# A change to a kernel

A Trainium2 kernel in raw Bass. Each change is traced through the code before it is run; then its result is given, and at the end why.

## The reference

~~~python
import numpy as np
import jax
import jax.numpy as jnp
def _softmax(x, axis=-1):
    return jax.nn.softmax(x, axis=axis)
def _gelu(x):
    return jax.nn.gelu(x, approximate=True)
def _silu(x):
    return jax.nn.silu(x)
def _sigmoid(x):
    return jax.nn.sigmoid(x)
def _layernorm(x, axis=-1, eps=1e-05):
    m = jnp.mean(x, axis=axis, keepdims=True)
    v = jnp.var(x, axis=axis, keepdims=True)
    return (x - m) / jnp.sqrt(v + eps)
def _scatter_add(tgt, idx, src, axis=0):
    return tgt.at[idx].add(src)
def _segment_sum(src, seg, n):
    return jax.ops.segment_sum(src, seg, n)
kernel_name = 'mk_adj_preln_d1_adj_r2_b4b1c4'
def setup_inputs(seed: int=0):
    np.random.seed(seed)
    _w = jnp.asarray
    def _rec_inputs():
        import jax
        import jax.numpy as jnp
        _gk = jax.random.key(seed)
        x = 7.22e-05 + 1 * jax.random.normal(jax.random.fold_in(_gk, 1), (8, 2048, 128), jnp.float32)
        _a = jax.random.bernoulli(jax.random.fold_in(_gk, 2), 0.00390625, (2048, 2048))
        _a = jnp.logical_or(_a, jnp.swapaxes(_a, -1, -2))
        _a = jnp.logical_or(_a, jnp.eye(2048, dtype=bool))
        _af = _a.astype(jnp.float32)
        _af = _af * jax.random.uniform(jax.random.fold_in(_gk, 3), (2048, 2048), jnp.float32, 0.05, 0.119748)
        adj = _af
        return (x, adj)
    x, adj = _rec_inputs()
    def _L0_gnn_setup():
        import jax, jax.numpy as jnp
        import numpy as np
        B, N, F_IN, F_OUT = (8, 2048, 128, 128)
        key = jax.random.key(seed)
        k1, k2, k3 = jax.random.split(key, 3)
        H = jax.random.normal(k1, (B, N, F_IN), dtype=jnp.float32)
        W = jax.random.normal(k2, (F_IN, F_OUT), dtype=jnp.float32) * (1.0 / np.sqrt(F_IN))
        A = jax.random.normal(k3, (N, N), dtype=jnp.float32) * (1.414 * np.sqrt(2.0 / (N + N)))
        return {'H': H, 'W': W, 'A': A}
    _L0_gnn_all = _L0_gnn_setup()
    _L0_gnn_in = {k: v for k, v in _L0_gnn_all.items() if k in ('W',)}
    del _L0_gnn_all
    return {'x': x, 'adj': adj, 'L0_gnn_W': _L0_gnn_in['W']}
def reference(x, adj, L0_gnn_W):
    import jax
    import jax.numpy as jnp
    def _L0_gnn_ref(H, W, A):
        import jax, jax.numpy as jnp
        import numpy as np
        B, N, F_IN, F_OUT = (8, 2048, 128, 128)
        HW = jnp.einsum('bnf,fo->bno', H, W)
        A_norm = jax.nn.relu((A + A.T) * 0.5)
        D = jnp.sum(A_norm, axis=1)
        D_safe = jnp.where(D > 0, D, 1.0)
        d_inv_sqrt = jnp.where(D > 0, D_safe ** (-0.5), 0.0)
        DAD = d_inv_sqrt[:, None] * A_norm * d_inv_sqrt[None, :]
        L_norm = jnp.eye(N, dtype=H.dtype) - DAD
        out = jnp.einsum('nm,bmo->bno', L_norm, HW)
        return jax.nn.relu(out)
    h = jnp.maximum(_layernorm(x, axis=-1), 0.0)
    x = x + _L0_gnn_ref(h, L0_gnn_W, adj)
    return x
_drawn_inputs = setup_inputs
def setup_inputs(seed=0):
    import zlib
    import numpy as np
    out = dict(_drawn_inputs(seed))
    spreads = {}
    factors = {}
    for name, (base, spread) in spreads.items():
        noise = np.random.default_rng([zlib.crc32(name.encode()), seed]).standard_normal(out[name].shape)
        drawn = base * np.exp(spread * noise) if base else spread * noise
        out[name] = jnp.asarray(drawn.astype(out[name].dtype))
    for name, factor in factors.items():
        out[name] = (out[name] * factor).astype(out[name].dtype)
    return out
~~~

## The kernel

This version passes the check below.

~~~python
from contextlib import ExitStack
import concourse.bass as bass
from concourse import mybir
ALU = mybir.AluOpType
ACT = mybir.ActivationFunctionType
F32 = mybir.dt.float32
F16 = mybir.dt.float16
P = 128
LN_EPS = 1e-5
LO_UP = 2048.0
G_UP = 512.0
def gnn_kernel(nc: bass.Bass, x: bass.AP, adj: bass.AP, W: bass.AP, out: bass.AP):
    B, N, F = x.shape
    NB = N // P
    CW = 512
    BPC = CW // P
    NCH = N // CW
    ROWS, COLS, XLN, DIAG = 4, 2, 5, 3
    HALF = NB // 2
    assert F == P and B % 2 == 0 and NB % BPC == 0
    row_at, col_at, at = [], [], 0
    for s in range(ROWS):
        row_at.append(at)
        at += (NB - s) * P
    for s in range(COLS):
        col_at.append(at)
        at += (NB - 1 - s) * P
    STAGE = at
    def blocks_of(first):
        return [(j, min(BPC, NB - j)) for j in range(first, NB, BPC)]
    t_before = [sum(len(blocks_of(s)) for s in range(k)) for k in range(NB + 1)]
    f_before = [sum(len(blocks_of(s + 1)) for s in range(k)) for k in range(NB + 1)]
    with ExitStack() as ctx:
        def sb(name, shape, dt):
            return ctx.enter_context(nc.sbuf_tensor(name, shape, dt))
        def psum(name, shape, dt):
            return ctx.enter_context(nc.psum_tensor(name, shape, dt))
        def sem(name):
            return ctx.enter_context(nc.semaphore(name))
        mat = sb("mat", [P, NB, 2, N], F16)
        stage = sb("stage", [P, STAGE], F32)
        xln = sb("xln", [P, XLN, 2, F], F32)
        g = sb("g", [P, 2, NB, 3, F], F16)
        diag = sb("diag", [P, DIAG, P], F32)
        norm2 = sb("norm2", [P, 2, F], F32)
        w_sb = sb("w_sb", [F, F], F32)
        ident = sb("ident", [P, P], F32)
        ident16 = sb("ident16", [P, P], F16)
        ones_hi = sb("ones_hi", [P, 1], F16)
        ones_lo = sb("ones_lo", [P, 1], F16)
        minus_half = sb("minus_half", [P, NB], F32)
        colacc = sb("colacc", [P, NB], F32)
        rowacc = sb("rowacc", [P, NB], F32)
        deg = sb("deg", [P, NB], F32)
        stats2 = sb("stats2", [P, NB, 2, 6], F32)
        mv2 = sb("mv2", [P, NB, 2, 2], F32)
        pre3 = sb("pre3", [P, NB, 3], F32)
        inv3 = sb("inv3", [P, NB, 3], F32)
        negmean2 = sb("negmean2", [P, NB, 2], F32)
        gain2 = sb("gain2", [P, NB, 2], F32)
        y_in = sb("y_in", [P, NB], F32)
        y_out = sb("y_out", [P, NB], F32)
        stats = sb("stats", [P, NB, 6], F32)
        mv = sb("mv", [P, NB, 2], F32)
        veps = sb("veps", [P, NB], F32)
        rstd = sb("rstd", [P, NB], F32)
        gain = sb("gain", [P, NB], F32)
        xs = stage[:, 0:2 * NB * F].rearrange("p (b t f) -> p b t f", b=2, t=NB)
        at = 2 * NB * F
        norm = stage[:, at:at + NB * F].rearrange("p (t f) -> p t f", t=NB)
        at += NB * F
        u_sb = stage[:, at:at + 2 * CW].rearrange("p (s n) -> p s n", s=2)
        at += 2 * CW
        o_sb = stage[:, at:at + 2 * CW].rearrange("p (s t f) -> p s t f", s=2, f=F)
        acc = psum("acc", [P, NCH, CW], F32)
        tp = psum("tp", [P, 2, CW], F32)
        ft = psum("ft", [P, 2, BPC, 2, P], F16)
        ident_zero = sem("ident_zero")
        ident_done = sem("ident_done")
        ident16_done = sem("ident16_done")
        consts_done = sem("consts_done")
        w_here = sem("w_here")
        row_here = [sem(f"row_here{s}") for s in range(ROWS)]
        col_here = [sem(f"col_here{s}") for s in range(COLS)]
        xln_here = [sem(f"xln_here{s}") for s in range(XLN)]
        piece_here = [sem(f"piece_here{i}") for i in range(NCH)]
        adjT_ready = sem("adjT_ready")
        sum_done = sem("sum_done")
        relu_done = sem("relu_done")
        hi_done = sem("hi_done")
        lo_done = sem("lo_done")
        colsum_ready = sem("colsum_ready")
        colacc_done = sem("colacc_done")
        deg_done = sem("deg_done")
        stats2_done = sem("stats2_done")
        mv2_done = sem("mv2_done")
        pre3_done = sem("pre3_done")
        inv3_done = sem("inv3_done")
        gain2_done = sem("gain2_done")
        negmean2_done = sem("negmean2_done")
        norm2_done = sem("norm2_done")
        ghi2_done = sem("ghi2_done")
        glo2_done = sem("glo2_done")
        gneg2_done = sem("gneg2_done")
        diag_copied = sem("diag_copied")
        diag_done = sem("diag_done")
        diag_hi_done = sem("diag_hi_done")
        shell_done = sem("shell_done")
        matT_ready = sem("matT_ready")
        matT_stored = sem("matT_stored")
        y_done = sem("y_done")
        x_here = [sem(f"x_here{s}") for s in range(2)]
        acc_ready = sem("acc_ready")
        u_ready = sem("u_ready")
        uw_ready = sem("uw_ready")
        relu_out_done = sem("relu_out_done")
        add_done = sem("add_done")
        stored = [sem(f"stored{s}") for s in range(2)]
        stats_done = sem("stats_done")
        mv_done = sem("mv_done")
        veps_done = sem("veps_done")
        rstd_done = sem("rstd_done")
        gain_done = sem("gain_done")
        norm_done = sem("norm_done")
        ghi_done = sem("ghi_done")
        glo_done = sem("glo_done")
        gneg_done = sem("gneg_done")
        x_blocks = x.rearrange("b (t p) f -> b p t f", p=P)
        out_blocks = out.rearrange("b (t p) f -> b p t f", p=P)
        def row_part(k, j, n):
            o = row_at[k % ROWS] + (j - k) * P
            return stage[:, o:o + n * P]
        def col_part(k, j):
            o = col_at[k % COLS] + (j - k - 1) * P
            return stage[:, o:o + P]
        def row_loads(k):
            return k // ROWS + (k % ROWS != 0)
        def col_loads(k):
            return k // COLS + (k % COLS != 0)
        beside = [[("T", s, i) for s in ({0: [2], 1: [3, 4]}.get(k, [k + 3])) if s < NB
                   for i in range(len(blocks_of(s)))] for k in range(NB)]
        uses = [("T", s, i) for s in range(2) for i in range(len(blocks_of(s)))]
        uses.append(("C", 0, 0))
        for k in range(NB):
            uses += beside[k]
            if k + 2 < NB:
                uses.append(("C", k + 1, 0))
        use_of = {u: n for n, u in enumerate(uses)}
        def tp_free(pe, n):
            if n >= 2:
                kind, k, i = uses[n - 2]
                if kind == "T":
                    pe.wait_ge(sum_done, t_before[k] + i + 1)
                else:
                    pe.wait_ge(colacc_done, k + 1)
        block = ctx.enter_context(nc.Block())
        @block.sync
        def _(sp):
            def load_shell(k):
                if k >= ROWS:
                    sp.wait_ge(lo_done, k - ROWS + 1)
                    sp.wait_ge(diag_copied, k - ROWS + 1)
                sp.dma_start(row_part(k, k, NB - k), adj[k * P:(k + 1) * P, k * P:N]).then_inc(row_here[k % ROWS], 16)
                if k + 1 < NB:
                    if k >= COLS:
                        sp.wait_ge(adjT_ready, t_before[k - COLS + 1])
                    dst = stage[:, col_at[k % COLS]:col_at[k % COLS] + (NB - 1 - k) * P]
                    sp.dma_start(dst.rearrange("p (j c) -> p j c", c=P),
                                 adj[(k + 1) * P:N, k * P:(k + 1) * P].rearrange("(j p) c -> p j c", p=P)
                                 ).then_inc(col_here[k % COLS], 16)
                load_xln(k)
            def load_xln(k):
                if k >= XLN:
                    sp.wait_ge(norm2_done, 2 * (k - XLN + 1))
                sp.dma_start(xln[:, k % XLN], x[0:2, k * P:(k + 1) * P, :].rearrange("b p f -> p b f")
                             ).then_inc(xln_here[k % XLN], 16)
            for i, (j, n) in enumerate(blocks_of(0)):
                sp.dma_start(row_part(0, j, n), adj[0:P, j * P:(j + n) * P]).then_inc(piece_here[i], 16)
                jc, nc_ = (1, n - 1) if j == 0 else (j, n)
                dst = stage[:, col_at[0] + (jc - 1) * P:col_at[0] + (jc - 1 + nc_) * P]
                sp.dma_start(dst.rearrange("p (j c) -> p j c", c=P),
                             adj[jc * P:(jc + nc_) * P, 0:P].rearrange("(j p) c -> p j c", p=P)
                             ).then_inc(piece_here[i], 16)
                if i == 0:
                    load_xln(0)
            for k in range(1, NB):
                load_shell(k)
                if k == 1:
                    sp.dma_start(w_sb[:, :], W).then_inc(w_here, 16)
            def load_x(b, par):
                for h in range(2):
                    ts = slice(h * HALF, (h + 1) * HALF)
                    sp.dma_start(xs[:, par, ts, :], x_blocks[b, :, ts, :]).then_inc(x_here[par], 16)
            sp.wait_ge(shell_done, NB)
            load_x(0, 0)
            load_x(1, 1)
            def store(b, j, par):
                sp.wait_ge(add_done, NCH * b + j + 1)
                sp.dma_start(out_blocks[b, :, j * BPC:(j + 1) * BPC, :], o_sb[:, par]).then_inc(stored[par], 16)
            for j in range(NCH):
                store(0, j, j % 2)
            with sp.Fori(0, B // 2 - 1) as i:
                for b, par in ((2 * i + 1, 1), (2 * i + 2, 0)):
                    sp.wait_ge(add_done, NCH * b)
                    load_x(b + 1, 1 - par)
                    for j in range(NCH):
                        store(b, j, j % 2)
            for j in range(NCH):
                store(B - 1, j, j % 2)
            for s in range(2):
                sp.wait_ge(stored[s], 16 * B * NCH // 2)
        @block.gpsimd
        def _(pool):
            nc.gpsimd.memset(ident[:, :], 0.0).then_inc(ident_zero, 1)
            pool.wait_ge(ident_zero, 1)
            nc.gpsimd.affine_select(out=ident[:, :], in_=ident[:, :], compare_op=ALU.not_equal, fill=1.0,
                                    base=0, pattern=[[-1, P]], channel_multiplier=1).then_inc(ident_done, 1)
            nc.gpsimd.memset(ones_hi[:, :], -LO_UP).then_inc(consts_done, 1)
            nc.gpsimd.memset(ones_lo[:, :], 1.0).then_inc(consts_done, 1)
            nc.gpsimd.memset(minus_half[:, :], -0.5).then_inc(consts_done, 1)
            nc.gpsimd.memset(colacc[:, 1:NB], 0.0).then_inc(consts_done, 1)
            pool.wait_ge(consts_done, 4)
            def copy_diag(k):
                pool.wait_ge(relu_done, k + 1)
                if k >= DIAG:
                    pool.wait_ge(shell_done, k - DIAG + 1)
                nc.gpsimd.tensor_scalar(diag[:, k % DIAG, :], row_part(k, k, 1), 1.0, 1.0, ALU.mult, ALU.mult
                                        ).then_inc(diag_copied, 1)
            def hi_half(k):
                if k + 1 < NB:
                    pool.wait_ge(relu_done, k + 1)
                    nc.gpsimd.tensor_scalar(mat[:, k, 0, (k + 1) * P:N], row_part(k, k + 1, NB - 1 - k),
                                            -1.0 / LO_UP, 1.0, ALU.mult, ALU.mult).then_inc(hi_done, 1)
            copy_diag(0)
            for k in range(NB):
                pool.wait_ge(mv2_done, k + 1)
                nc.gpsimd.tensor_scalar(pre3[:, k, 0:2], mv2[:, k, :, 1], LN_EPS, None, ALU.add
                                        ).then_inc(pre3_done, 1)
                nc.gpsimd.tensor_scalar(negmean2[:, k, :], mv2[:, k, :, 0], -1.0, 1.0, ALU.mult, ALU.mult
                                        ).then_inc(negmean2_done, 1)
                pool.wait_ge(relu_done, k + 1)
                if k >= 1:
                    pool.wait_ge(colacc_done, k)
                nc.gpsimd.tensor_tensor(deg[:, k:k + 1], rowacc[:, k:k + 1], colacc[:, k:k + 1], ALU.add
                                        ).then_inc(deg_done, 1)
                pool.wait_ge(deg_done, k + 1)
                nc.gpsimd.tensor_scalar(pre3[:, k, 2:3], deg[:, k:k + 1], 0.0, deg[:, k:k + 1], ALU.is_le, ALU.add
                                        ).then_inc(pre3_done, 1)
                pool.wait_ge(pre3_done, 2 * k + 2)
                nc.gpsimd.tensor_tensor(inv3[:, k, :], pre3[:, k, :], minus_half[:, 0:3], ALU.pow
                                        ).then_inc(inv3_done, 1)
                pool.wait_ge(inv3_done, k + 1)
                nc.gpsimd.tensor_scalar(gain2[:, k, :], inv3[:, k, 0:2], inv3[:, k, 2:3], G_UP, ALU.mult, ALU.mult
                                        ).then_inc(gain2_done, 1)
                pool.wait_ge(negmean2_done, k + 1)
                pool.wait_ge(gain2_done, k + 1)
                for b in range(2):
                    nc.gpsimd.tensor_scalar(norm2[:, b, :], xln[:, k % XLN, b, :], negmean2[:, k, b:b + 1],
                                            gain2[:, k, b:b + 1], ALU.add, ALU.mult).then_inc(norm2_done, 1)
                if k not in (0, 2):
                    hi_half(k + 1)
                pool.wait_ge(ghi2_done, k + 1)
                nc.gpsimd.tensor_scalar(g[:, :, k, 2, :], g[:, :, k, 0, :], -1.0 / LO_UP, 1.0, ALU.mult, ALU.mult
                                        ).then_inc(gneg2_done, 1)
                if k in (0, 2):
                    hi_half(k + 1)
                if k + 1 < NB:
                    copy_diag(k + 1)
                pool.wait_ge(glo2_done, k + 1)
            nc.gpsimd.tensor_scalar(y_in[:, :], inv3[:, :, 2], G_UP, 1.0, ALU.mult, ALU.mult).then_inc(y_done, 1)
            nc.gpsimd.tensor_scalar(y_out[:, :], inv3[:, :, 2], LO_UP / G_UP, 1.0, ALU.mult, ALU.mult
                                    ).then_inc(y_done, 1)
            pool.wait_ge(y_done, 2)
            def add_x(b, j, par):
                pool.wait_ge(relu_out_done, NCH * b + j + 1)
                o = o_sb[:, j % 2]
                nc.gpsimd.tensor_tensor(o, o, xs[:, par, j * BPC:(j + 1) * BPC, :], ALU.add).then_inc(add_done, 1)
            def gains(b):
                pool.wait_ge(mv_done, b - 1)
                nc.gpsimd.nop(nofuse=True)
                nc.gpsimd.tensor_scalar(veps[:, :], mv[:, :, 1], LN_EPS, None, ALU.add).then_inc(veps_done, 1)
                pool.wait_ge(veps_done, b - 1)
                nc.gpsimd.tensor_tensor(rstd[:, :], veps[:, :], minus_half[:, :], ALU.pow).then_inc(rstd_done, 1)
                pool.wait_ge(rstd_done, b - 1)
                nc.gpsimd.tensor_tensor(gain[:, :], rstd[:, :], y_in[:, :], ALU.mult).then_inc(gain_done, 1)
            def g_neg(b, h, par):
                pool.wait_ge(glo_done, 2 * (b - 2) + h + 1)
                nc.gpsimd.nop(nofuse=True)
                t = slice(h * HALF, (h + 1) * HALF)
                nc.gpsimd.tensor_scalar(g[:, par, t, 2, :], g[:, par, t, 0, :], -1.0 / LO_UP, 1.0,
                                        ALU.mult, ALU.mult).then_inc(gneg_done, 1)
            pool.wait_ge(x_here[0], 32)
            for j in range(NCH - 1):
                add_x(0, j, 0)
            with pool.Fori(0, B // 2 - 1) as i:
                for b, par in ((2 * i + 1, 1), (2 * i + 2, 0)):
                    add_x(b - 1, NCH - 1, 1 - par)
                    gains(b + 1)
                    pool.wait_ge(x_here[par], 32 * (i + 2 - par))
                    add_x(b, 0, par)
                    g_neg(b + 1, 0, 1 - par)
                    add_x(b, 1, par)
                    g_neg(b + 1, 1, 1 - par)
                    add_x(b, 2, par)
            add_x(B - 2, NCH - 1, 0)
            for j in range(NCH):
                add_x(B - 1, j, 1)
        @block.vector
        def _(dve):
            def sums(k, first=0, last=NCH):
                for i, (j, n) in list(enumerate(blocks_of(k)))[first:last]:
                    c = t_before[k] + i
                    if k == 0:
                        dve.wait_ge(piece_here[i], 32)
                    elif i == 0:
                        dve.wait_ge(row_here[k % ROWS], 16 * row_loads(k))
                    dve.wait_ge(adjT_ready, c + 1)
                    bank = use_of["T", k, i] % 2
                    nc.vector.tensor_tensor(row_part(k, j, n), row_part(k, j, n), tp[:, bank, 0:n * P], ALU.add
                                            ).then_inc(sum_done, 1)
            def add_colsums(k):
                if k == 0:
                    dve.wait_ge(consts_done, 4)
                dve.wait_ge(colsum_ready, k + 1)
                c = colacc[:, k + 1:NB]
                nc.vector.tensor_tensor(c, c, tp[:, use_of["C", k, 0] % 2, k + 1:NB], ALU.add).then_inc(colacc_done, 1)
            def statistics2(k):
                dve.wait_ge(xln_here[k % XLN], 16 * (k // XLN + 1))
                for b in range(2):
                    nc.vector.bn_stats(stats2[:, k, b, :], xln[:, k % XLN, b, :]).then_inc(stats2_done, 1)
                dve.wait_ge(stats2_done, 2 * k + 2)
                nc.vector.bn_aggr(mv2[:, k, 0, :], stats2[:, k, 0, :])
                nc.vector.bn_aggr(mv2[:, k, 1, :], stats2[:, k, 1, :]).then_inc(mv2_done, 1)
            def lo_half(k):
                if k + 1 < NB:
                    dve.wait_ge(hi_done, k + 1)
                    nc.vector.scalar_tensor_tensor(
                        out=mat[:, k, 1, (k + 1) * P:N], in0=mat[:, k, 0, (k + 1) * P:N], scalar=LO_UP,
                        in1=row_part(k, k + 1, NB - 1 - k), op0=ALU.mult, op1=ALU.add).then_inc(lo_done, 1)
            def diagonal(k):
                d = diag[:, k % DIAG, :]
                dve.wait_ge(pre3_done, 2 * k + 2)
                dve.wait_ge(diag_copied, k + 1)
                nc.vector.scalar_tensor_tensor(out=d, in0=ident[:, :], scalar=pre3[:, k, 2:3], in1=d,
                                               op0=ALU.mult, op1=ALU.subtract).then_inc(diag_done, 1)
            def finish_lo(k):
                dve.wait_ge(ghi2_done, k + 1)
                nc.vector.scalar_tensor_tensor(out=g[:, :, k, 1, :], in0=norm2[:, :, :], scalar=0.0,
                                               in1=g[:, :, k, 0, :], op0=ALU.max, op1=ALU.subtract
                                               ).then_inc(glo2_done, 1)
                dve.wait_ge(diag_hi_done, k + 1)
                nc.vector.scalar_tensor_tensor(
                    out=mat[:, k, 1, k * P:(k + 1) * P], in0=mat[:, k, 0, k * P:(k + 1) * P], scalar=LO_UP,
                    in1=diag[:, k % DIAG, :], op0=ALU.mult, op1=ALU.subtract).then_inc(shell_done, 1)
            dve.wait_ge(ident_done, 1)
            nc.vector.tensor_copy(ident16[:, :], ident[:, :]).then_inc(ident16_done, 1)
            statistics2(0)
            sums(0)
            lo_half(0)
            diagonal(0)
            finish_lo(0)
            sums(1)
            add_colsums(0)
            statistics2(1)
            sums(2)
            lo_half(1)
            diagonal(1)
            finish_lo(1)
            add_colsums(1)
            statistics2(2)
            sums(3, 0, 2)
            lo_half(2)
            diagonal(2)
            finish_lo(2)
            sums(3, 2)
            sums(4)
            statistics2(3)
            lo_half(3)
            for k in range(2, NB - 1):
                add_colsums(k)
                if k + 3 < NB:
                    sums(k + 3, 0, 1)
                if k + 2 < NB:
                    statistics2(k + 2)
                if k + 3 < NB:
                    sums(k + 3, 1, 2)
                diagonal(k + 1)
                if k + 3 < NB:
                    sums(k + 3, 2)
                finish_lo(k + 1)
                if k + 2 < NB:
                    lo_half(k + 2)
            def layernorm(b, b_index, par):
                dve.wait_ge(x_here[par], 32 * (b_index + 1))
                for t in range(NB):
                    i = nc.vector.bn_stats(stats[:, t, :], xs[:, par, t, :])
                i.then_inc(stats_done, 1)
                dve.wait_ge(stats_done, b - 1)
                nc.vector.nop(nofuse=True)
                for t in range(NB):
                    i = nc.vector.bn_aggr(mv[:, t, :], stats[:, t, :])
                i.then_inc(mv_done, 1)
                dve.wait_ge(gain_done, b - 1)
                for h in range(2):
                    for t in range(HALF):
                        tt = h * HALF + t
                        i = nc.vector.tensor_scalar(norm[:, tt, :], xs[:, par, tt, :], mv[:, tt, 0:1],
                                                    gain[:, tt:tt + 1], ALU.subtract, ALU.mult)
                    i.then_inc(norm_done, 1)
                    dve.wait_ge(ghi_done, 2 * (b - 2) + h + 1)
                    ts = slice(h * HALF, (h + 1) * HALF)
                    nc.vector.scalar_tensor_tensor(out=g[:, par, ts, 1, :], in0=norm[:, ts, :], scalar=0.0,
                                                   in1=g[:, par, ts, 0, :], op0=ALU.max, op1=ALU.subtract
                                                   ).then_inc(glo_done, 1)
            with dve.Fori(0, B // 2 - 1) as i:
                layernorm(2 * i + 2, i + 1, 0)
                layernorm(2 * i + 3, i + 1, 1)
        @block.scalar
        def _(act):
            def relu(k):
                if k == 0:
                    for h, total in ((0, rowacc), (1, colacc)):
                        act.wait_ge(sum_done, (h + 1) * NCH // 2)
                        r = row_part(0, h * HALF, HALF)
                        i = nc.scalar.activation(r, r, ACT.Relu, scale=0.5 * LO_UP, accum_out=total[:, 0:1])
                    i.then_inc(relu_done, 1)
                    return
                act.wait_ge(sum_done, t_before[k + 1])
                r = row_part(k, k, NB - k)
                nc.scalar.activation(r, r, ACT.Relu, scale=0.5 * LO_UP, accum_out=rowacc[:, k:k + 1]
                                     ).then_inc(relu_done, 1)
            def mirror(k, i):
                if i < len(blocks_of(k + 1)):
                    j, n = blocks_of(k + 1)[i]
                    c = f_before[k] + i
                    act.wait_ge(matT_ready, c + 1)
                    nc.scalar.activation(mat[:, j:j + n, :, k * P:(k + 1) * P], ft[:, c % 2, 0:n], ACT.Copy
                                         ).then_inc(matT_stored, 1)
            def finish(k):
                act.wait_ge(norm2_done, 2 * k + 2)
                nc.scalar.activation(g[:, :, k, 0, :], norm2[:, :, :], ACT.Relu).then_inc(ghi2_done, 1)
                act.wait_ge(diag_done, k + 1)
                nc.scalar.activation(mat[:, k, 0, k * P:(k + 1) * P], diag[:, k % DIAG, :], ACT.Copy,
                                     scale=1.0 / LO_UP).then_inc(diag_hi_done, 1)
            relu(0)
            act.wait_ge(relu_done, 1)
            nc.scalar.activation(mat[:, 0, 0, P:N], row_part(0, 1, NB - 1), ACT.Copy, scale=-1.0 / LO_UP
                                 ).then_inc(hi_done, 1)
            finish(0)
            relu(1)
            mirror(0, 0)
            mirror(0, 1)
            relu(2)
            finish(1)
            mirror(0, 2)
            mirror(0, 3)
            mirror(1, 0)
            mirror(1, 1)
            finish(2)
            relu(3)
            mirror(1, 2)
            mirror(1, 3)
            for k in range(2, NB):
                if k + 2 < NB:
                    relu(k + 2)
                mirror(k, 0)
                mirror(k, 1)
                if k + 1 < NB:
                    finish(k + 1)
                mirror(k, 2)
                mirror(k, 3)
            def u_copy(c, j):
                act.wait_ge(acc_ready, c + 1)
                nc.scalar.activation(u_sb[:, j % 2], acc[:, j, :], ACT.Copy).then_inc(u_ready, 1)
            def relu_out(c, j, first_users):
                act.wait_ge(uw_ready, c + 1)
                if first_users is not None:
                    act.wait_ge(stored[j % 2], 16 * first_users)
                for t in range(BPC):
                    i = nc.scalar.activation(o_sb[:, j % 2, t, :], tp[:, j % 2, t * P:(t + 1) * P], ACT.Relu,
                                             scale=y_out[:, j * BPC + t:j * BPC + t + 1])
                i.then_inc(relu_out_done, 1)
            act.wait_ge(y_done, 2)
            u_copy(0, 0)
            u_copy(1, 1)
            for j in range(2, NCH):
                act.wait_ge(uw_ready, j - 1)
                u_copy(j, j)
                relu_out(j - 2, j - 2, None)
            relu_out(NCH - 2, NCH - 2, 1)
            def g_hi(b, h, par):
                act.wait_ge(norm_done, 2 * (b - 2) + h + 1)
                ts = slice(h * HALF, (h + 1) * HALF)
                if h == 0:
                    act.wait_ge(acc_ready, NCH * (b - 1))
                nc.scalar.activation(g[:, par, ts, 0, :], norm[:, ts, :], ACT.Relu).then_inc(ghi_done, 1)
            def batch(b, par, ln):
                for j in range(NCH):
                    if ln and j >= NCH - 2:
                        g_hi(b + 1, j - (NCH - 2), 1 - par)
                    c = NCH * b + j
                    act.wait_ge(uw_ready, c - 1)
                    u_copy(c, j)
                    relu_out(c - 1, (j - 1) % NCH, 2 * b + (j - 1) // 2)
            with act.Fori(0, B // 2 - 1) as i:
                batch(2 * i + 1, 1, True)
                batch(2 * i + 2, 0, True)
            batch(B - 1, 1, False)
            relu_out(NCH * B - 1, NCH - 1, (NCH * B - 1) // 2)
        @block.tensor
        def _(pe):
            def adj_transposes(k, i, j, n):
                use = use_of["T", k, i]
                if k == 0:
                    pe.wait_ge(piece_here[i], 32)
                elif i == 0:
                    pe.wait_ge(row_here[k % ROWS], 16 * row_loads(k))
                    if k + 1 < NB:
                        pe.wait_ge(col_here[k % COLS], 16 * col_loads(k))
                tp_free(pe, use)
                for b in range(n):
                    src = row_part(k, k, 1) if j + b == k else col_part(k, j + b)
                    t = nc.tensor.transpose(tp[:, use % 2, b * P:(b + 1) * P], src, ident[:, :])
                t.then_inc(adjT_ready, 1)
            def mat_transposes(k, i, j, n):
                c = f_before[k] + i
                if c >= 2:
                    pe.wait_ge(matT_stored, c - 1)
                for b in range(n):
                    for h in range(2):
                        t = nc.tensor.transpose(ft[:, c % 2, b, h, :], mat[:, k, h, (j + b) * P:(j + b + 1) * P],
                                                ident16[:, :])
                t.then_inc(matT_ready, 1)
            def column_sums(k):
                pe.wait_ge(lo_done, k + 1)
                use = use_of["C", k, 0]
                tp_free(pe, use)
                for j in range(k + 1, NB):
                    for h, ones in ((0, ones_hi), (1, ones_lo)):
                        m = nc.tensor.matmul(tp[:, use % 2, j:j + 1], mat[:, k, h, j * P:(j + 1) * P], ones[:, :],
                                             start=(h == 0), stop=(h == 1))
                m.then_inc(colsum_ready, 1)
            def products(m, j, par):
                cols = slice(j * CW, (j + 1) * CW)
                nc.tensor.matmul(acc[:, j, :], g[:, par, m, 0, :], mat[:, m, 0, cols], start=(m == 0), stop=False)
                nc.tensor.matmul(acc[:, j, :], g[:, par, m, 1, :], mat[:, m, 0, cols], start=False, stop=False)
                return nc.tensor.matmul(acc[:, j, :], g[:, par, m, 2, :], mat[:, m, 1, cols],
                                        start=False, stop=(m == NB - 1))
            def times_w(c, j, ordinary):
                pe.wait_ge(u_ready, c + 1)
                if ordinary:
                    pe.wait_ge(relu_out_done, c - 1)
                for t in range(BPC):
                    i = nc.tensor.matmul(tp[:, j % 2, t * P:(t + 1) * P], u_sb[:, j % 2, t * P:(t + 1) * P],
                                         w_sb[:, :], start=True, stop=True)
                i.then_inc(uw_ready, 1)
            pe.wait_ge(ident_done, 1)
            pe.wait_ge(ident16_done, 1)
            pe.wait_ge(consts_done, 2)
            for k in range(2):
                for i, (j, n) in enumerate(blocks_of(k)):
                    adj_transposes(k, i, j, n)
            for k in range(NB):
                if k >= 1:
                    pe.wait_ge(matT_stored, f_before[k])
                pe.wait_ge(glo2_done, k + 1)
                pe.wait_ge(gneg2_done, k + 1)
                pe.wait_ge(shell_done, k + 1)
                each = -(-len(beside[k]) // NCH)
                mirror = blocks_of(k + 1)
                for j in range(NCH):
                    last = products(k, j, 0)
                    if k == NB - 1:
                        last.then_inc(acc_ready, 1)
                        if j == 1:
                            pe.wait_ge(w_here, 16)
                        if j >= 1:
                            times_w(j - 1, j - 1, j - 1 >= 2)
                    if k == 0 and j == 0:
                        column_sums(0)
                    for _, s, i in beside[k][j * each:(j + 1) * each]:
                        adj_transposes(s, i, *blocks_of(s)[i])
                    if j < len(mirror):
                        mat_transposes(k, j, *mirror[j])
                if k + 2 < NB:
                    column_sums(k + 1)
            def batch(b, par, waits_for_g=True):
                for j in range(NCH):
                    c = NCH * b + j
                    pe.wait_ge(u_ready, c - NCH + 1)
                    for m in range(NB):
                        if waits_for_g and j == 0 and m % HALF == 0:
                            pe.wait_ge(glo_done, 2 * (b - 2) + m // HALF + 1)
                            pe.wait_ge(gneg_done, 2 * (b - 2) + m // HALF + 1)
                        last = products(m, j, par)
                    last.then_inc(acc_ready, 1)
                    times_w(c - 1, (j - 1) % NCH, True)
            batch(1, 1, waits_for_g=False)
            with pe.Fori(1, B // 2) as i:
                batch(2 * i, 0)
                batch(2 * i + 1, 1)
            times_w(NCH * B - 1, NCH - 1, True)
_INS = ['x', 'adj', 'L0_gnn_W']
_OUTS = [((8, 2048, 128), 'float32')]
def kernel(**inputs):
    import numpy as _np
    import concourse.bacc as _bacc
    from concourse import mybir as _mybir
    from concourse.bass_utils import run_bass_kernel_spmd as _run
    nc = _bacc.Bacc("TRN2", target_bir_lowering=False, num_devices=1)
    arrays, args = {}, []
    for name in _INS:
        a = _np.ascontiguousarray(inputs[name])
        arrays[f"in_{name}_dram"] = a
        args.append(nc.dram_tensor(f"in_{name}_dram", a.shape, _mybir.dt.from_np(a.dtype), kind="ExternalInput").ap())
    for i, (shape, dtype) in enumerate(_OUTS):
        dt = _mybir.dt.from_np(_np.dtype(dtype))
        args.append(nc.dram_tensor(f"out_{i}_dram", shape, dt, kind="ExternalOutput").ap())
    gnn_kernel(nc, *args)
    r = _run(nc, [arrays], core_ids=[0])
    got = tuple(r.results[0][f"out_{i}_dram"] for i in range(len(_OUTS)))
    return got[0]
~~~

## The check

Each version is built for the chip and then run in the instruction-level simulator with its race detector on. The run must end, and the outputs must be finite and agree with the reference within bounds. A version can fail by a data race, a semaphore race, a deadlock, NaN or inf, wrong values, a read of memory that it has not written, or a refusal by the build. The simulator fills memory that was never written with NaN and refuses most reads of bytes that still belong to an earlier tile. The race detector takes semaphore waits and drains, with what follows from them, as order. Queue order serves between TensorE's matmuls and transposes, except in the row-tile case below; on another engine it does not order a compute instruction's write after an earlier compute instruction's read, whatever the distance. It also counts as data races, when nothing orders them, two engines on one PSUM bank and 32-partition quadrant, reads included; two matmuls from different row tiles of one tiling mode into one bank and quadrant; and two Pool instructions in which different Q7 cores both read or both write the same 16 partitions, the cores being counted from each operand's start partition. A wait on an engine's compute instruction covers its earlier compute instructions. Most reads of SBUF or PSUM bytes last written under another tensor's name are refused, padding included.

## Change 1, to the kernel above

~~~diff
--- before.py
+++ after.py
@@ -15,8 +15,9 @@
     CW = 512
     BPC = CW // P
     NCH = N // CW
-    ROWS, COLS, XLN, DIAG = 4, 2, 5, 3
+    ROWS, COLS, XLN, DIAG = 4, 2, 4, 3
     HALF = NB // 2
+    SHORT = 2
     assert F == P and B % 2 == 0 and NB % BPC == 0
     row_at, col_at, at = [], [], 0
     for s in range(ROWS):
@@ -42,7 +43,7 @@
         xln = sb("xln", [P, XLN, 2, F], F32)
         g = sb("g", [P, 2, NB, 3, F], F16)
         diag = sb("diag", [P, DIAG, P], F32)
-        norm2 = sb("norm2", [P, 2, F], F32)
+        norm2 = sb("norm2", [P, 2, 2, F], F32)
         w_sb = sb("w_sb", [F, F], F32)
         ident = sb("ident", [P, P], F32)
         ident16 = sb("ident16", [P, P], F16)
@@ -137,14 +138,25 @@
             return k // ROWS + (k % ROWS != 0)
         def col_loads(k):
             return k // COLS + (k % COLS != 0)
-        beside = [[("T", s, i) for s in ({0: [2], 1: [3, 4]}.get(k, [k + 3])) if s < NB
-                   for i in range(len(blocks_of(s)))] for k in range(NB)]
-        uses = [("T", s, i) for s in range(2) for i in range(len(blocks_of(s)))]
-        uses.append(("C", 0, 0))
-        for k in range(NB):
-            uses += beside[k]
-            if k + 2 < NB:
-                uses.append(("C", k + 1, 0))
+        def T(s, *chunks):
+            return [("T", s, i) for i in chunks if s < NB and i < len(blocks_of(s))]
+        def M(s, i):
+            return [("M", s, i)] if i < len(blocks_of(s + 1)) else []
+        def C(s):
+            return [("C", s, 0)] if s + 1 < NB else []
+        ahead = T(0, 0, 1, 2, 3) + T(1, 0, 1) + C(0)
+        beside = [
+            [T(1, 2), T(1, 3), T(2, 0, 1), M(0, 0) + T(2, 2) + M(0, 1) + T(2, 3)],
+            [C(1) + M(0, 2), M(0, 3) + M(1, 0), T(3, 0) + M(1, 1), T(3, 1) + M(1, 2)],
+            [C(2) + M(1, 3) + T(3, 2), M(2, 0) + T(3, 3), M(2, 1) + T(4, 0), M(2, 2) + T(4, 1)],
+            [C(3) + M(2, 3) + T(4, 2), M(3, 0) + T(5, 0), M(3, 1) + T(5, 1), T(5, 2) + M(3, 2)],
+            [C(4) + T(6, 0), M(4, 0) + T(6, 1), M(4, 1) + T(6, 2), C(5) + T(7, 0) + M(4, 2)],
+            [M(5, 0) + C(6) + T(7, 1), M(5, 1) + T(7, 2), M(5, 2) + T(8, 0), T(8, 1)],
+        ]
+        for k in range(len(beside), NB):
+            beside.append([M(k, 0) + C(k + 1) + T(k + 3, 0)] + [M(k, i) + T(k + 3, i) for i in range(1, NCH)])
+        in_order = ahead + [u for step in beside for part in step for u in part]
+        uses = [u for u in in_order if u[0] != "M"]
         use_of = {u: n for n, u in enumerate(uses)}
         def tp_free(pe, n):
             if n >= 2:
@@ -231,8 +243,7 @@
                     pool.wait_ge(relu_done, k + 1)
                     nc.gpsimd.tensor_scalar(mat[:, k, 0, (k + 1) * P:N], row_part(k, k + 1, NB - 1 - k),
                                             -1.0 / LO_UP, 1.0, ALU.mult, ALU.mult).then_inc(hi_done, 1)
-            copy_diag(0)
-            for k in range(NB):
+            def chain(k):
                 pool.wait_ge(mv2_done, k + 1)
                 nc.gpsimd.tensor_scalar(pre3[:, k, 0:2], mv2[:, k, :, 1], LN_EPS, None, ALU.add
                                         ).then_inc(pre3_done, 1)
@@ -254,19 +265,32 @@
                                         ).then_inc(gain2_done, 1)
                 pool.wait_ge(negmean2_done, k + 1)
                 pool.wait_ge(gain2_done, k + 1)
+                if k >= 2:
+                    pool.wait_ge(glo2_done, k - 1)
                 for b in range(2):
-                    nc.gpsimd.tensor_scalar(norm2[:, b, :], xln[:, k % XLN, b, :], negmean2[:, k, b:b + 1],
+                    nc.gpsimd.tensor_scalar(norm2[:, k % 2, b, :], xln[:, k % XLN, b, :], negmean2[:, k, b:b + 1],
                                             gain2[:, k, b:b + 1], ALU.add, ALU.mult).then_inc(norm2_done, 1)
-                if k not in (0, 2):
-                    hi_half(k + 1)
+            def g_neg2(k):
                 pool.wait_ge(ghi2_done, k + 1)
                 nc.gpsimd.tensor_scalar(g[:, :, k, 2, :], g[:, :, k, 0, :], -1.0 / LO_UP, 1.0, ALU.mult, ALU.mult
                                         ).then_inc(gneg2_done, 1)
-                if k in (0, 2):
-                    hi_half(k + 1)
+            copy_diag(0)
+            chain(0)
+            g_neg2(0)
+            copy_diag(1)
+            chain(1)
+            for k in range(NB):
                 if k + 1 < NB:
-                    copy_diag(k + 1)
-                pool.wait_ge(glo2_done, k + 1)
+                    g_neg2(k + 1)
+                if k + 2 < NB:
+                    if k < SHORT:
+                        copy_diag(k + 2)
+                        chain(k + 2)
+                        hi_half(k + 2)
+                    else:
+                        hi_half(k + 2)
+                        copy_diag(k + 2)
+                        chain(k + 2)
             nc.gpsimd.tensor_scalar(y_in[:, :], inv3[:, :, 2], G_UP, 1.0, ALU.mult, ALU.mult).then_inc(y_done, 1)
             nc.gpsimd.tensor_scalar(y_out[:, :], inv3[:, :, 2], LO_UP / G_UP, 1.0, ALU.mult, ALU.mult
                                     ).then_inc(y_done, 1)
@@ -345,7 +369,7 @@
                                                op0=ALU.mult, op1=ALU.subtract).then_inc(diag_done, 1)
             def finish_lo(k):
                 dve.wait_ge(ghi2_done, k + 1)
-                nc.vector.scalar_tensor_tensor(out=g[:, :, k, 1, :], in0=norm2[:, :, :], scalar=0.0,
+                nc.vector.scalar_tensor_tensor(out=g[:, :, k, 1, :], in0=norm2[:, k % 2], scalar=0.0,
                                                in1=g[:, :, k, 0, :], op0=ALU.max, op1=ALU.subtract
                                                ).then_inc(glo2_done, 1)
                 dve.wait_ge(diag_hi_done, k + 1)
@@ -359,37 +383,66 @@
             lo_half(0)
             diagonal(0)
             finish_lo(0)
-            sums(1)
+            sums(1, 0, 2)
             add_colsums(0)
+            sums(1, 2)
             statistics2(1)
-            sums(2)
+            sums(2, 0, 2)
+            diagonal(1)
+            sums(2, 2, 3)
             lo_half(1)
-            diagonal(1)
             finish_lo(1)
+            sums(2, 3)
+            statistics2(2)
             add_colsums(1)
-            statistics2(2)
             sums(3, 0, 2)
+            diagonal(2)
             lo_half(2)
-            diagonal(2)
             finish_lo(2)
+            statistics2(3)
+            add_colsums(2)
             sums(3, 2)
-            sums(4)
-            statistics2(3)
+            sums(4, 0, 2)
+            diagonal(3)
             lo_half(3)
-            for k in range(2, NB - 1):
-                add_colsums(k)
+            finish_lo(3)
+            statistics2(4)
+            add_colsums(3)
+            sums(4, 2)
+            sums(5)
+            diagonal(4)
+            lo_half(4)
+            finish_lo(4)
+            statistics2(5)
+            add_colsums(4)
+            sums(6, 0, 2)
+            lo_half(5)
+            sums(6, 2)
+            diagonal(5)
+            finish_lo(5)
+            add_colsums(5)
+            sums(7, 0, 1)
+            statistics2(6)
+            lo_half(6)
+            diagonal(6)
+            finish_lo(6)
+            add_colsums(6)
+            sums(7, 1)
+            statistics2(7)
+            lo_half(7)
+            sums(8)
+            for k in range(6, NB - 1):
+                diagonal(k + 1)
+                finish_lo(k + 1)
+                if k + 2 < NB:
+                    add_colsums(k + 1)
                 if k + 3 < NB:
                     sums(k + 3, 0, 1)
                 if k + 2 < NB:
                     statistics2(k + 2)
+                    lo_half(k + 2)
                 if k + 3 < NB:
-                    sums(k + 3, 1, 2)
-                diagonal(k + 1)
-                if k + 3 < NB:
-                    sums(k + 3, 2)
-                finish_lo(k + 1)
-                if k + 2 < NB:
-                    lo_half(k + 2)
+                    sums(k + 3, 1)
             def layernorm(b, b_index, par):
                 dve.wait_ge(x_here[par], 32 * (b_index + 1))
                 for t in range(NB):
@@ -438,7 +491,7 @@
                                          ).then_inc(matT_stored, 1)
             def finish(k):
                 act.wait_ge(norm2_done, 2 * k + 2)
-                nc.scalar.activation(g[:, :, k, 0, :], norm2[:, :, :], ACT.Relu).then_inc(ghi2_done, 1)
+                nc.scalar.activation(g[:, :, k, 0, :], norm2[:, k % 2], ACT.Relu).then_inc(ghi2_done, 1)
                 act.wait_ge(diag_done, k + 1)
                 nc.scalar.activation(mat[:, k, 0, k * P:(k + 1) * P], diag[:, k % DIAG, :], ACT.Copy,
                                      scale=1.0 / LO_UP).then_inc(diag_hi_done, 1)
@@ -448,27 +501,45 @@
                                  ).then_inc(hi_done, 1)
             finish(0)
             relu(1)
+            act.wait_ge(relu_done, 2)
+            nc.scalar.activation(mat[:, 1, 0, 2 * P:N], row_part(1, 2, NB - 2), ACT.Copy, scale=-1.0 / LO_UP
+                                 ).then_inc(hi_done, 1)
             mirror(0, 0)
+            finish(1)
+            relu(2)
             mirror(0, 1)
-            relu(2)
-            finish(1)
             mirror(0, 2)
             mirror(0, 3)
+            finish(2)
             mirror(1, 0)
+            relu(3)
             mirror(1, 1)
-            finish(2)
-            relu(3)
             mirror(1, 2)
             mirror(1, 3)
-            for k in range(2, NB):
+            mirror(2, 0)
+            finish(3)
+            mirror(2, 1)
+            mirror(2, 2)
+            mirror(2, 3)
+            relu(4)
+            mirror(3, 0)
+            finish(4)
+            mirror(3, 1)
+            mirror(3, 2)
+            relu(5)
+            mirror(4, 0)
+            finish(5)
+            mirror(4, 1)
+            relu(6)
+            mirror(4, 2)
+            for k in range(5, NB):
+                if k + 1 < NB:
+                    finish(k + 1)
+                mirror(k, 0)
                 if k + 2 < NB:
                     relu(k + 2)
-                mirror(k, 0)
                 mirror(k, 1)
-                if k + 1 < NB:
-                    finish(k + 1)
                 mirror(k, 2)
-                mirror(k, 3)
             def u_copy(c, j):
                 act.wait_ge(acc_ready, c + 1)
                 nc.scalar.activation(u_sb[:, j % 2], acc[:, j, :], ACT.Copy).then_inc(u_ready, 1)
@@ -557,17 +628,21 @@
             pe.wait_ge(ident_done, 1)
             pe.wait_ge(ident16_done, 1)
             pe.wait_ge(consts_done, 2)
-            for k in range(2):
-                for i, (j, n) in enumerate(blocks_of(k)):
-                    adj_transposes(k, i, j, n)
+            def others(steps):
+                for kind, k, i in steps:
+                    if kind == "T":
+                        adj_transposes(k, i, *blocks_of(k)[i])
+                    elif kind == "M":
+                        mat_transposes(k, i, *blocks_of(k + 1)[i])
+                    else:
+                        column_sums(k)
+            others(ahead)
             for k in range(NB):
                 if k >= 1:
-                    pe.wait_ge(matT_stored, f_before[k])
+                    pe.wait_ge(matT_stored, f_before[k - 1] + 1)
                 pe.wait_ge(glo2_done, k + 1)
                 pe.wait_ge(gneg2_done, k + 1)
                 pe.wait_ge(shell_done, k + 1)
-                each = -(-len(beside[k]) // NCH)
-                mirror = blocks_of(k + 1)
                 for j in range(NCH):
                     last = products(k, j, 0)
                     if k == NB - 1:
@@ -576,14 +651,7 @@
                             pe.wait_ge(w_here, 16)
                         if j >= 1:
                             times_w(j - 1, j - 1, j - 1 >= 2)
-                    if k == 0 and j == 0:
-                        column_sums(0)
-                    for _, s, i in beside[k][j * each:(j + 1) * each]:
-                        adj_transposes(s, i, *blocks_of(s)[i])
-                    if j < len(mirror):
-                        mat_transposes(k, j, *mirror[j])
-                if k + 2 < NB:
-                    column_sums(k + 1)
+                    others(beside[k][j])
             def batch(b, par, waits_for_g=True):
                 for j in range(NCH):
                     c = NCH * b + j
~~~

### Trace

1. The hunks in order.
- `XLN` goes from 5 to 4, and `SHORT = 2` appears. This touches the `xln` slots, the `xln_here` semaphores and the `norm2_done` gate of `load_xln`.
- `norm2` becomes `[P, 2, 2, F]`, indexed `k % 2`.
- `beside` and `uses` are rewritten as explicit lists of T (adj transposes, `tp`), M (mat transposes, `ft`) and C (column sums, `tp`).
- Pool: `chain`, `g_neg2`, `hi_half` and `copy_diag` are reordered. A `glo2_done` wait moves into `chain`. `hi_half(1)` leaves Pool.
- DVE: a new hand-written order, with `norm2[:, k % 2]`.
- ACT: it computes the hi half of shell 1, and `finish`, `relu` and `mirror` are reordered.
- PE: `others(...)` walks the lists, and the wait on `matT_stored` becomes `f_before[k - 1] + 1`.

2. Space. `xln` loses 2*128*4 = 1024 bytes per partition and `norm2` gains 1024. The net growth is zero.

3. `xln` with 4 slots. Does `load_xln(4)` overwrite slot 0 too early? It waits `norm2_done` >= 2, after both normalisations of shell 0. The `bn_stats` reads come before them through `mv2_done`. Closed by `sp.wait_ge(norm2_done, 2 * (k - XLN + 1))`.

4. `norm2` with 2 slots. `chain(2)` rewrites slot 0 after `glo2_done` >= 1. `finish_lo(0)` waited on `ghi2_done` >= 1, so the ACT read is covered as well. `pool.wait_ge(glo2_done, k - 1)` closes this.

5. `hi_done` now has ACT increments 1 and 2 and Pool increments from 3. Can Pool's first one stand in for ACT's second? `hi_half(2)` waits `relu_done` >= 3, and `relu(2)` follows ACT's hi instruction for shell 1; a wait on an engine's compute instruction covers its earlier compute instructions. The sources are written too: `act.wait_ge(relu_done, 2)` precedes the read of `row_part(1, 2, NB - 2)`. No semaphore race.

6. List completeness. `blocks_of(0..3)` have 4 chunks each (shell 3 starts at 3, 7, 11, 15), so `t_before[4]` = 16. `blocks_of(4..7)` have 3 each and 8 has 2. T runs (0,0)…(3,3), (4,0)…(8,1) in order, then `k+3`. M runs (0,0)…(5,2), then `M(k, i)`. C runs 0, 1, 2, 3, 4, 5, 6, then `k+1`. Nothing is missing or doubled.

7. `tp` uses: 0-3 T0, 4 T10, 5 T11, 6 C0, 7 T12, 8 T13, 9 T20, 10 T21, 11 T22, 12 T23, 13 C1, 14 T30, 15 T31, 16 C2, 17 T32, 18 T33, 19 T40, 20 T41, 21 C3, and on to 30 C5, 31 T70, 32 C6, 37 C7, 38 T90. DVE consumes in exactly this order, including `sums(7, 0, 1)` between C5 and C6. Each use n waits for use n-2's consumer, so the banks are guarded.

8. Is `matT_stored` >= `f_before[k-1] + 1` enough for `products(k)`? Row k of `mat` needs, from each shell s < k, the chunk holding row k. From shell k-1 that is chunk 0, and mirrors complete in shell order on ACT. For k = 1 the value is 1, for k = 2 it is 5, and for k = 15 it covers the only chunk of shell 14. The data is complete.

9. Progress through step 0. PE issues `ahead`, where C0 waits `lo_done` >= 1. Then come T12, T13 (needs `colacc_done` 1), T20, T21, M00, T22, M01 and T23. DVE's `diagonal(1)` needs `pre3_done` 4, which `chain(1)` gives from `relu_done` 2, `mv2_done` 2 and `colacc_done` 1. ACT passes `relu(1)` at `sum_done` 8, then mirror(0,0), then `finish(1)`. `lo_half(1)` has `hi_done` 2. After T23, `sum_done` reaches 12 and `relu(2)` runs. All of it moves.

10. Step 1. Entry needs `matT_stored` 1, which is present. C1 waits `lo_done` 2. M02 (c = 2) waits stored 1. M03 (c = 3) waits 2, mirror(0,1), which follows `relu(2)` and is reached. M10 (c = 4) waits 3, and T30 follows. M11 (c = 5) waits 4, mirror(0,3), which comes before `finish(2)`. T31 is issued. M12 (c = 6) waits 5, mirror(1,0), which follows `finish(2)`. That needs `diag_done` 3. DVE reaches `diagonal(2)` after T30 and T31, both issued before M12, and `chain(2)` supplies `pre3_done` 6 and `norm2_done` 6. So mirror(1,0) completes and `matT_stored` = 5.

11. Step 2. Entry needs stored 5, `glo2_done` 3, `gneg2_done` 3 and `shell_done` 3, all reachable: `hi_half(2)` follows `chain(2)`, and `g_neg2(2)` needs `ghi2_done` 3. After `products(2, 0, 0)` the list reads `C(2) + M(1, 3) + T(3, 2)`. C2 passes with `lo_done` 3 and T30 consumed.
M(1,3) has c = `f_before[1]` + 3 = 4 + 3 = 7. Its line `pe.wait_ge(matT_stored, c - 1)` demands 6, which is mirror(1,1).

12. Where does ACT stand then? Its order is `finish(2)`, `mirror(1, 0)`, `relu(3)`, `mirror(1, 1)`. `relu(3)` runs `act.wait_ge(sum_done, t_before[k + 1])`, that is 16. At this point DVE has added T0 to T2 (12) plus T30 and T31, so `sum_done` = 14. Increments 15 and 16 belong to T32 and T33. PE issues T32 after M(1,3) in the same part, and T33 in the next part, `M(2, 0) + T(3, 3)`.

13. Can any other route break this circle? PE executes its waits in program order, so T32 cannot pass the wait of M(1,3). DVE is past `add_colsums(2)` and stands in `sums(3, 2)` at `adjT_ready` 15, with 14 given. `matT_stored` is raised only by `mirror`, on ACT's one in-order stream. The cycle is closed: PE waits for mirror(1,1), ACT stands before `relu(3)` waiting for sums 15 and 16, DVE waits for transposes T32 and T33, and those wait behind PE. The old order avoided it: all of shell 3's transposes were issued in step 1 (`{0: [2], 1: [3, 4]}`), with `relu(3)` ahead of mirror(1,2).

14. Remaining places, briefly. `copy_diag(3)` waits `shell_done` 1, already reached. Every M(s, ·) follows C(s), whose `lo_done` wait orders both halves of row s. Nothing before the stop reads unwritten data.

15. Weighing. The cycle uses fixed counts, 6 against 5 and 16 against 14, and does not depend on timing. No race or unwritten read was found on the path to it. The forecast is a hang in PE's step k = 2, at the wait of mat transpose (1,3).

Verdict before the run: it deadlocks (chance of passing: 3 in 100).

### Result

The version deadlocked.

~~~text
DeadlockException: Deadlock detected!
simulate(): machine quiescent with 54 timeline(s) still parked — deadlock:
  core 0 I-1328: parked on SemWait { wait: SyncWait { sync_type: semaphore, id: 120, ant_name: Some("sum_done"), wait_mode: sem_ge_imm, wait_value: Some(16), wait_reg: None }, receive_overhead_ns: 8 }
  core 0 I-1955: parked on SemWait { wait: SyncWait { sync_type: semaphore, id: 142, ant_name: Some("matT_stored"), wait_mode: sem_ge_imm, wait_value: Some(6), wait_reg: None }, receive_overhead_ns: 29 }
[cut]
~~~

## Trying a fix

Steps 11 to 13 found this fault: I-1328 is ACT's `relu(3)` wait for `sum_done` 16, and I-1955 is PE's M(1,3) wait for `matT_stored` 6. ACT must store mirror(1,1), and also mirror(1,2) for M(2,0) ahead of T(3,3), before `relu(3)`.

~~~diff
--- before.py
+++ after.py
@@ -513,7 +513,7 @@
             finish(2)
             mirror(1, 0)
-            relu(3)
             mirror(1, 1)
             mirror(1, 2)
+            relu(3)
             mirror(1, 3)
             mirror(2, 0)
~~~

Mirrors (1,1) and (1,2) raise `matT_stored` to 6 and 7, so M(1,3), T(3,2), M(2,0) and T(3,3) issue and DVE reaches `sum_done` 16. M(2,1) then needs 8, from mirror(1,3) after `relu(3)`. The risk is a later circle in the hand-written lists. Counting on, M(2,2) needs 9, M(3,2) 13, M(4,2) 16 and M(5,2) 19, each stored before a blocking `relu` or `finish`. Slots and space are unchanged; a hidden race weighs little. Chance of passing: 90 in 100.

The patched version passed the check.

The run confirms that the cycle is gone and that the check finds no other stop or race; the patched version was not run on a chip. The patch cures the fault. It gives up only the place of `relu(3)` ahead of mirrors (1,1) and (1,2). The lists of step 2 could be mended instead, with T(3,2) and T(3,3) put behind C(2) and ahead of M(1,3); no run tested that.

## Why change 1 failed

The deciding rule comes from the code: a wait cannot be met by an instruction that stands behind it, directly or through the waits of other in-order streams. Before the change `mirror(1, 1)` stood ahead of `relu(3)` on ACT, so the store that M(1,3) wants did not depend on sums 15 and 16. A chip would hang too (not run): the Trainium skill's "Debugging Trainium Hangs" lists unsatisfiable semaphore waits as a cause.

The trace in hindsight. The forecast of a hang was right, and steps 11 to 13 decided it: both counts that they name are the values that the message prints. Step 14 is incomplete on `copy_diag(3)`: besides `shell_done` 1 it waits for `relu_done` 4, so Pool very likely stands behind `relu(3)` as well, as a consequence and not a cause. The failing run settles the cycle only. The patched version keeps the lists, the two `norm2` slots, the four `xln` slots and the split `hi_done` increments, and its pass supports the closures of steps 2 to 8 under this checker. No step rested on left-out lines.

To carry over. When hand-written issue orders on several engines are reshuffled, take each wait (here the two-slot reuse wait for `c - 1` on `matT_stored`), find the instruction that gives that count, and check that neither it nor anything ahead of it on its engine waits, directly or through other engines, for work queued behind that wait.
